# A change to a kernel

A Trainium2 kernel in raw Bass. Each change is traced through the code before it is run; then its result is given, and at the end why.

## The inputs

From the reference program:

~~~python
kernel_name = 'mk_recurrent_d2_jaxref_r8_5c15aa'
~~~

The reference program's inputs, by name, type and shape:

~~~text
L0_attn_hidden_states: float32 [8, 256, 256]
L0_attn_qkv_w: float32 [6144, 256]
L0_attn_out_w: float32 [256, 2048]
L0_attn_gate_w: float32 [2048, 256]
L0_attn_norm_w: float32 [2048]
L0_ffn_weight: int8 [256, 256]
L0_ffn_w_scale: float32 [256, 1]
L0_ffn_bias: float32 [256]
L1_attn_Wq: float32 [256, 256]
L1_attn_bq: float32 [256]
L1_attn_Wk: float32 [256, 256]
L1_attn_bk: float32 [256]
L1_attn_Wv: float32 [256, 256]
L1_attn_bv: float32 [256]
L1_attn_Wo: float32 [256, 256]
L1_attn_bo: float32 [256]
L1_ffn_expert_bias: float32 [8]
L1_ffn_gate_w: float32 [8, 256]
L1_ffn_w1: float32 [8, 128, 256]
L1_ffn_w2: float32 [8, 256, 128]
L1_ffn_w3: float32 [8, 128, 256]
L1_ffn_sw1: float32 [128, 256]
L1_ffn_sw2: float32 [256, 128]
L1_ffn_sw3: float32 [128, 256]
~~~

## The kernel

This version passes the check below. Parts that the changes do not touch are left out, as marked.

~~~python
from contextlib import ExitStack
import concourse.bass as bass
from concourse import mybir
ALU = mybir.AluOpType
ACT = mybir.ActivationFunctionType
AX = mybir.AxisListType
F32 = mybir.dt.float32
F32R = mybir.dt.float32r
F16 = mybir.dt.float16
BF16 = mybir.dt.bfloat16
I8 = mybir.dt.int8
I32 = mybir.dt.int32
U32 = mybir.dt.uint32
P = 128
BATCHES, SEQ, HID = 8, 256, 256
TOK = BATCHES * SEQ
TILES = TOK // P
CH = HID // P
HEADS0, D0 = 32, 64
PAIRS = HEADS0 // 2
GROUP = 512
GROUPS = TOK // GROUP
GT = GROUP // P
COLS = 4 * P
WROW = CH * COLS + HID + 1
STEPS = PAIRS * GROUPS
BODY = 2 * GROUPS
ROUND = 12582912.0
HEADS1, D1 = 16, 16
EXPERTS = 8
EX = EXPERTS + 1
EG = 3
BT = SEQ // P
UNITS = BT * (EX // EG)
def wait(eng, sem, value):
    if isinstance(value, int) and value <= 0:
        return
    eng.wait_ge(sem, value)
def slopes():
    base = 1.0 / 2.0 ** (8.0 / HEADS0)
    factor = 1.0 - 0 / (32 - 1 + 1e-05) + 1e-05
    return [base ** (h + 1.0) * factor for h in range(HEADS0)]
def build(nc, x_d, w0_d, ffn_w_d, ffn_sc_d, ffn_b_d, wqkv1_d, wo1_d, bq_d, bk_d, bv_d, bo_d,
          ebias_d, router_d, w13_d, w2_d, out_d):
    with ExitStack() as keep:
        def ksb(name, shape, dt):
            return keep.enter_context(nc.sbuf_tensor(name, shape, dt))
        bank = [keep.enter_context(nc.psum_tensor(f"bank{i}", [P, 512], F32)) for i in range(8)]
        x = ksb("x", [P, TILES, HID], F32)
        acc = ksb("acc", [P, TILES, HID], F32)
        ssq = ksb("ssq", [P, TOK], F32)
        g16 = ksb("g16", [P, TILES, HID], F16)
        ident = ksb("ident", [P, P], F32)
        identb = ksb("identb", [P, P], BF16)
        with ExitStack() as layer0:
            xn_hi = layer0.enter_context(nc.sbuf_tensor("xn_hi", [P, CH, TOK], F32R))
            xn_lo = layer0.enter_context(nc.sbuf_tensor("xn_lo", [P, CH, TOK], F32R))
            decay = layer0.enter_context(nc.sbuf_tensor("decay", [P, HEADS0, 2 * P], F32))
            norm_and_ffn(nc, bank, x, g16, ident, identb, xn_hi, xn_lo, decay, ssq, acc,
                         x_d, ffn_w_d, ffn_sc_d, ffn_b_d)
            linear_attention(nc, bank, xn_hi, xn_lo, decay, acc, ssq, w0_d)
        layer_one(nc, bank, x, acc, ssq, g16, ident, identb, wqkv1_d, wo1_d, bq_d, bk_d, bv_d, bo_d,
                  ebias_d, router_d, w13_d, w2_d, out_d)
def norm_and_ffn(nc, bank, x, g16, ident, identb, xn_hi, xn_lo, decay, ssq, acc,
                 x_d, ffn_w_d, ffn_sc_d, ffn_b_d):
    with ExitStack() as ctx:
        def sb(name, shape, dt):
            return ctx.enter_context(nc.sbuf_tensor(name, shape, dt))
        def sem(name):
            return ctx.enter_context(nc.semaphore(name))
        xn = sb("xn", [P, TILES, HID], F32)
        qr = sb("qr", [P, TILES, HID], F32)
        q16 = sb("q16", [P, TILES, HID], BF16)
        qT = sb("qT", [P, TILES // 2, CH, SEQ], BF16)
        stats = sb("stats", [P, TILES, 6], F32)
        mv = sb("mv", [P, TILES, 2], F32)
# ... lines 77 to 119 left out
        NG = TILES // 4
        NB = TILES // 2
        @block.sync
        def _(sp):
            xv = x_d.rearrange("(g t p) d -> g p t d", g=NG, p=P)
            for g in range(NG):
                sp.dma_start(x[:, 4 * g:4 * g + 4, :], xv[g]).then_inc(x_in[g], 16)
            sp.dma_start(w8[:], ffn_w_d.rearrange("(c p) n -> p c n", p=P)).then_inc(w_in, 16)
            sp.dma_start(w_sc[:], ffn_sc_d).then_inc(w_in, 16)
            sp.dma_start(bias[:], ffn_b_d).then_inc(w_in, 16)
        @block.gpsimd
        def _(pool):
            pool.memset(half[:], -0.5).then_inc(consts, 1)
            pool.memset(ident[:], 0.0).then_inc(consts, 1)
            pool.memset(identb[:], 0.0).then_inc(consts, 1)
            pool.wait_ge(consts, 3)
            pool.affine_select(out=ident[:], in_=ident[:], compare_op=ALU.not_equal, fill=1.0,
                               base=0, pattern=[[-1, P]], channel_multiplier=1).then_inc(idents, 1)
            pool.affine_select(out=identb[:], in_=identb[:], compare_op=ALU.not_equal, fill=1.0,
                               base=0, pattern=[[-1, P]], channel_multiplier=1).then_inc(idents, 1)
            pool.iota(dist_i[:], pattern=[[1, 2 * P]], base=0, channel_multiplier=-1).then_inc(dist_ready, 1)
            pool.wait_ge(dist_ready, 1)
            pool.tensor_scalar(dist[:], dist_i[:], 0.0, 1.0, ALU.max, ALU.mult).then_inc(dist_ready, 1)
            for g in range(NG):
                pool.wait_ge(var_done, g + 1)
                s = slice(4 * g, 4 * g + 4)
                pool.tensor_tensor(rstd[:, s], var[:, s], half[:, s], ALU.pow).then_inc(rstd_done, 1)
            pool.wait_ge(decay_exp, HEADS0)
            pool.affine_select(out=decay[:, :, 0:P], in_=decay[:, :, 0:P], compare_op=ALU.is_ge, fill=0.0,
                               base=0, pattern=[[0, HEADS0], [1, P]], channel_multiplier=-1)\
                .then_inc(decay_ready, 1)
            pool.memset(ssq[:], 0.0).then_inc(decay_ready, 1)
            pool.memset(acc[:], 0.0).then_inc(decay_ready, 1)
        @block.vector
        def _(dve):
            for g in range(NG):
# ... lines 156 to 161 left out
                dve.wait_ge(mv_done, 4 * g + 4)
                s = slice(4 * g, 4 * g + 4)
                dve.tensor_scalar(var[:, s], mv[:, s, 1], 1e-5, None, ALU.add).then_inc(var_done, 1)
            dve.wait_ge(w_in, 48)
            dve.tensor_copy(wb[:], w8[:].bitcast(I8)).then_inc(wb_done, 1)
            for g in range(NG):
                s = slice(4 * g, 4 * g + 4)
                dve.wait_ge(rstd_done, g + 1)
                for t in range(4 * g, 4 * g + 4):
                    dve.tensor_scalar(xn[:, t, :], x[:, t, :], mv[:, t, 0:1], rstd[:, t:t + 1],
                                      ALU.subtract, ALU.mult).then_inc(xn_done, 1)
                dve.wait_ge(xn_done, 4 * g + 4)
                dve.tensor_reduce(absmax[:, s], xn[:, s, :], AX.X, ALU.max,
                                  apply_absolute_value=True).then_inc(absmax_done, 1)
                dve.wait_ge(absmax_done, g + 1)
                dve.tensor_scalar(in_sc[:, s], absmax[:, s], 1e-7, 1.0 / 127.0, ALU.max, ALU.mult)\
# ... lines 178 to 189 left out
                for b in range(2 * g, 2 * g + 2):
                    dve.wait_ge(hi_done, b + 1)
                    c = slice(b * SEQ, (b + 1) * SEQ)
                    dve.tensor_tensor(xn_lo[:, :, c], bank[b % 2][:].rearrange("p (c n) -> p c n", c=CH),
                                      xn_hi[:, :, c].bitcast(F32), ALU.subtract).then_inc(lo_done, 1)
            for b in range(NB):
                dve.wait_ge(lin_done, b + 1)
# ... lines 197 to 216 left out
        def _(act):
            act.wait_ge(dist_ready, 2)
            for h, s in enumerate(slopes()):
                act.activation(decay[:, h, :], dist[:], ACT.Exp, scale=-float(s)).then_inc(decay_exp, 1)
            def copy_q(b):
                act.wait_ge(qT_done, b + 1)
                act.activation(qT[:, b], bank[2 + b % 2][:, 0:256].bitcast(BF16)
                               .rearrange("p (c n) -> p c n", c=CH), ACT.Copy).then_inc(qT_copied, 1)
            for b in range(NB):
                act.wait_ge(xT_done, b + 1)
                act.activation(xn_hi[:, :, b * SEQ:(b + 1) * SEQ],
                               bank[b % 2][:].rearrange("p (c n) -> p c n", c=CH), ACT.Copy).then_inc(hi_done, 1)
                copy_q(b)
            for b in range(NB):
                act.wait_ge(z_done, 2 * b + 2)
                if b >= 2:
                    act.wait_ge(g_done, b - 1)
                act.activation(sg16[:, b % 2], z16[:, b % 2], ACT.Sigmoid).then_inc(sig_done, 1)
        @block.tensor
        def _(pe):
            pe.wait_ge(idents, 2)
            pe.wait_ge(wb_done, 1)
            def linear(b):
                pe.wait_ge(qT_copied, b + 1)
                if b >= 2:
                    pe.wait_ge(z_step, 2 * b - 2)
                for m in range(2):
                    for c in range(CH):
                        last = pe.matmul(bank[4 + b % 2][:, m * HID:(m + 1) * HID],
                                         qT[:, b, c, m * P:(m + 1) * P], wb[:, c, :],
                                         start=(c == 0), stop=(c == CH - 1))
                last.then_inc(lin_done, 1)
            for b in range(NB):
                pe.wait_ge(xn_done, 2 * b + 2)
                if b >= 2:
                    pe.wait_ge(lo_done, b - 1)
                for m in range(2):
                    for c in range(CH):
                        last = pe.transpose(bank[b % 2][:, c * SEQ + m * P:c * SEQ + (m + 1) * P],
                                            xn[:, 2 * b + m, c * P:(c + 1) * P], ident[:])
                last.then_inc(xT_done, 1)
                pe.wait_ge(q_done, b // 2 + 1)
                if b >= 2:
                    pe.wait_ge(qT_copied, b - 1)
                for m in range(2):
                    for c in range(CH):
                        last = pe.transpose(bank[2 + b % 2][:].bitcast(BF16)[:, c * SEQ + m * P:c * SEQ + (m + 1) * P],
                                            q16[:, 2 * b + m, c * P:(c + 1) * P], identb[:])
                last.then_inc(qT_done, 1)
            for b in range(NB):
                linear(b)
def linear_attention(nc, bank, xn_hi, xn_lo, decay, acc, ssq, w0_d):
    with ExitStack() as ctx:
        def sb(name, shape, dt):
            return ctx.enter_context(nc.sbuf_tensor(name, shape, dt))
        def sem(name):
            return ctx.enter_context(nc.semaphore(name))
        stage = [sb(f"w_stage{i}", [P, WROW], F32) for i in range(2)]
        w_hi = [sb(f"w_hi{i}", [P, CH, COLS], F32R) for i in range(2)]
        w_lo = [sb(f"w_lo{i}", [P, CH, COLS], F32R) for i in range(2)]
        wo = [sb(f"wo{i}", [P, HID], F32) for i in range(2)]
        q = sb("q", [P, 2, GROUP], F32)
        k = sb("k", [P, 2, GROUP], F32)
        v = sb("v", [P, 2, GT, P], F32)
        th = sb("th", [P, 2, GROUP], F32)
        aw = sb("aw", [P, 4, 3 * P], F32)
        gated = sb("gated", [P, GROUP], F32)
        sq = sb("sq", [P, 2, GROUP], F32)
        w_in = [sem(f"w0_in{i}") for i in range(2)]
        w_split = sem("w_split")
        w_hi_done = sem("w_hi_done")
        wo_ready = sem("wo_ready")
        projected = sem("projected")
        activated = sem("activated")
        scored = sem("scored")
        decayed = sem("decayed")
        attended = sem("attended")
        squared = sem("squared")
        ssq_added = sem("ssq_added")
        gated_done = sem("gated_done")
        out_done = sem("out_done")
        acc_done = sem("acc_done")
        block = ctx.enter_context(nc.Block())
        @block.sync
        def _(sp):
            def load(pair, i):
                wait(sp, w_split, pair - 1)
                wait(sp, wo_ready, pair - 1)
                sp.dma_start(stage[i][:], w0_d[pair]).then_inc(w_in[i], 16)
            load(0, 0)
            load(1, 1)
            with sp.Fori(1, PAIRS // 2) as it:
                load(2 * it, 0)
                load(2 * it + 1, 1)
        @block.gpsimd
        def _(pool):
            def split(pair, i):
                pool.wait_ge(w_hi_done, pair + 1)
                wide = stage[i][:, 0:CH * COLS].rearrange("p (c n) -> p c n", c=CH)
                pool.tensor_tensor(w_lo[i][:], wide, w_hi[i][:].bitcast(F32), ALU.subtract).then_inc(w_split, 1)
            def add_squares(t, s):
                pool.wait_ge(squared, t + 1)
                g = s % GROUPS
                wait(pool, ssq_added, t + 1 - GROUPS)
                pool.tensor_tensor(ssq[:, g * GROUP:(g + 1) * GROUP], ssq[:, g * GROUP:(g + 1) * GROUP],
                                   sq[:, s % 2, :], ALU.add).then_inc(ssq_added, 1)
            def steps(it, last=False):
                for s in range(BODY):
                    add_squares(it * BODY + s, s)
                    if s == 0:
                        split(2 * it + 1, 1)
                    if s == GROUPS and not last:
                        split(2 * it + 2, 0)
            split(0, 0)
            steps(0)
            with pool.Fori(1, STEPS // BODY - 1) as it:
                steps(it)
            steps(STEPS // BODY - 1, True)
        @block.scalar
        def _(act):
            def silu(n, s, what, src, dst):
                act.wait_ge(projected, 4 * n + what + 1)
                act.activation(dst, src, ACT.Silu).then_inc(activated, 1)
            def qkv(n, s):
                silu(n, s, 0, bank[0][:], q[:, s % 2, :])
                silu(n, s, 1, bank[1][:], k[:, s % 2, :])
                silu(n, s, 2, bank[0][:], v[:, s % 2].rearrange("p t n -> p (t n)"))
            def gate(n, s):
                act.wait_ge(projected, 4 * n + 4)
                wait(act, gated_done, n - 1)
                act.activation(th[:, s % 2, :], bank[1][:], ACT.Tanh, scale=0.5).then_inc(activated, 1)
            def high_weights(pair, i, turn):
                wait(act, projected, 4 * GROUPS * (pair - 1))
                act.wait_ge(w_in[i], 16 * (turn + 1))
                act.activation(w_hi[i][:], stage[i][:, 0:CH * COLS].rearrange("p (c n) -> p c n", c=CH),
                               ACT.Copy).then_inc(w_hi_done, 1)
            def square(t, s):
                act.wait_ge(attended, t + 1)
                wait(act, ssq_added, t - 1)
                act.activation(sq[:, s % 2, :], bank[4][:], ACT.Square).then_inc(squared, 1)
            def steps(it, last=False):
                for s in range(BODY):
                    t = it * BODY + s
                    more = not (last and s == BODY - 1)
                    if s == 0:
                        high_weights(2 * it + 1, 1, it)
                    if s == GROUPS and not last:
                        high_weights(2 * it + 2, 0, it + 1)
                    if more:
                        qkv(t + 1, s + 1)
                    square(t, s)
                    if more:
                        gate(t + 1, s + 1)
            high_weights(0, 0, 0)
            qkv(0, 0)
            gate(0, 0)
            steps(0)
            with act.Fori(1, STEPS // BODY - 1) as it:
                steps(it)
            steps(STEPS // BODY - 1, True)
        @block.vector
        def _(dve):
            def out_weights(pair, i, turn):
                wait(dve, out_done, 2 * GROUPS * (pair - 1))
                dve.wait_ge(w_in[i], 16 * (turn + 1))
                dve.tensor_scalar(wo[i][:], stage[i][:, CH * COLS:CH * COLS + HID],
                                  stage[i][:, WROW - 1:WROW], 0.5, ALU.mult, ALU.mult).then_inc(wo_ready, 1)
            def decays(t, j, pair):
                dve.wait_ge(scored, 4 * t + j + 1)
                head = 2 * pair + j % 2
                dve.tensor_tensor(aw[:, j, 0:2 * P], bank[2 + j % 2][:, 0:2 * P], decay[:, head, :], ALU.mult)
                dve.tensor_tensor(aw[:, j, 2 * P:3 * P], bank[2 + j % 2][:, 2 * P:3 * P],
                                  decay[:, head, 0:P], ALU.mult).then_inc(decayed, 1)
            def gates(t, s):
                dve.wait_ge(squared, t + 1)
                dve.wait_ge(activated, 4 * t + 4)
                dve.scalar_tensor_tensor(gated[:], th[:, s % 2, :], 1.0, bank[4][:], ALU.add, ALU.mult)\
                    .then_inc(gated_done, 1)
            def accumulate(t, s, u):
                dve.wait_ge(out_done, 2 * t + u + 1)
                wait(dve, acc_done, 2 * (t - GROUPS) + u + 1)
                m = GT * (s % GROUPS) + 2 * u
                part = acc[:, m:m + 2, :].rearrange("p t n -> p (t n)")
                dve.tensor_tensor(part, bank[5 + u][:], part, ALU.add).then_inc(acc_done, 1)
            def steps(it, last=False):
                for s in range(BODY):
                    t = it * BODY + s
                    for j in range(4):
                        decays(t, j, 2 * it + s // GROUPS)
                    gates(t, s)
                    if s == 0:
                        out_weights(2 * it + 1, 1, it)
                    if s == GROUPS and not last:
                        out_weights(2 * it + 2, 0, it + 1)
                    for u in range(2):
                        accumulate(t, s, u)
            out_weights(0, 0, 0)
            steps(0)
            with dve.Fori(1, STEPS // BODY - 1) as it:
                steps(it)
            steps(STEPS // BODY - 1, True)
        @block.tensor
        def _(pe):
            def columns(n, s, what, out):
                i, g = (s // GROUPS) % 2, s % GROUPS
                toks = slice(g * GROUP, (g + 1) * GROUP)
                cols = slice(what * P, (what + 1) * P)
                for c in range(CH):
                    for a, b in ((w_hi, xn_hi), (w_hi, xn_lo), (w_lo, xn_hi)):
                        last = pe.matmul(out, a[i][:, c, cols], b[:, c, toks],
                                         start=(c == 0 and a is w_hi and b is xn_hi),
                                         stop=(c == CH - 1 and a is w_lo))
                last.then_inc(projected, 1)
            def query(n, s, pair):
                pe.wait_ge(w_split, pair + 1)
                wait(pe, activated, 4 * n - 1)
                columns(n, s, 0, bank[0][:])
            def key(n, s):
                wait(pe, activated, 4 * n)
                columns(n, s, 1, bank[1][:])
            def value(n, s):
                i, g = (s // GROUPS) % 2, s % GROUPS
                pe.wait_ge(activated, 4 * n + 1)
                for m in range(GT):
                    toks = slice(g * GROUP + m * P, g * GROUP + (m + 1) * P)
                    for c in range(CH):
                        for a, b in ((xn_hi, w_hi), (xn_hi, w_lo), (xn_lo, w_hi)):
                            last = pe.matmul(bank[0][:, m * P:(m + 1) * P], a[:, c, toks],
                                             b[i][:, c, 2 * P:3 * P],
                                             start=(c == 0 and a is xn_hi and b is w_hi),
                                             stop=(c == CH - 1 and a is xn_lo))
                last.then_inc(projected, 1)
            def gate(n, s):
                pe.wait_ge(activated, 4 * n + 2)
                columns(n, s, 3, bank[1][:])
            def scores(t, s, j):
                pe.wait_ge(activated, 4 * t + 2)
                wait(pe, decayed, 4 * t + j - 1)
                b, r = (j // 2) * SEQ, slice(D0 * (j % 2), D0 * (j % 2 + 1))
                out = bank[2 + j % 2]
                pe.matmul(out[:, 0:2 * P], k[r, s % 2, b:b + P], q[r, s % 2, b:b + SEQ], start=True, stop=True)
                pe.matmul(out[:, 2 * P:3 * P], k[r, s % 2, b + P:b + SEQ], q[r, s % 2, b + P:b + SEQ],
                          start=True, stop=True).then_inc(scored, 1)
            def attend(t, s):
                pe.wait_ge(decayed, 4 * t + 4)
                pe.wait_ge(activated, 4 * t + 3)
                wait(pe, gated_done, t)
                wait(pe, squared, t)
                for b in range(2):
                    for tile in range(2):
                        for h in range(2):
                            r = slice(D0 * h, D0 * (h + 1))
                            cols = aw[:, 2 * b + h, 0:2 * P] if tile == 0 else aw[:, 2 * b + h, 2 * P:3 * P]
                            last = pe.matmul(bank[4][r, b * SEQ + tile * P:(b + 1) * SEQ], v[:, s % 2, 2 * b + tile, r],
                                             cols, start=(tile == 0), stop=(tile == 1))
                last.then_inc(attended, 1)
            def back(t, s, pair):
                i = (s // GROUPS) % 2
                pe.wait_ge(gated_done, t + 1)
                pe.wait_ge(wo_ready, pair + 1)
                for u in range(2):
                    wait(pe, acc_done, 2 * t + u - 1)
                    for m in range(2):
                        toks = slice((2 * u + m) * P, (2 * u + m + 1) * P)
                        last = pe.matmul(bank[5 + u][:, m * HID:(m + 1) * HID], gated[:, toks], wo[i][:],
                                         start=True, stop=True)
                    last.then_inc(out_done, 1)
            def steps(it, last=False):
                for s in range(BODY):
                    t = it * BODY + s
                    more = not (last and s == BODY - 1)
                    scores(t, s, 0)
                    scores(t, s, 1)
                    if more:
                        query(t + 1, s + 1, 2 * it + (s + 1) // GROUPS)
                    scores(t, s, 2)
                    scores(t, s, 3)
                    if more:
                        key(t + 1, s + 1)
                        value(t + 1, s + 1)
                    attend(t, s)
                    if more:
                        gate(t + 1, s + 1)
                    back(t, s, 2 * it + s // GROUPS)
            query(0, 0, 0)
            key(0, 0)
            value(0, 0)
            gate(0, 0)
            steps(0)
            with pe.Fori(1, STEPS // BODY - 1) as it:
                steps(it)
            steps(STEPS // BODY - 1, True)
HEAD_OF_UP = [1, 3, 5, 7, 9, 11]
def transposes_before_head(h):
    return h + sum(a + 1 < h for a in HEAD_OF_UP)
def transposes_before_unit(u):
    return HEAD_OF_UP[u] + 2 + u
TURNS = HEADS1 + UNITS
def layer_one(nc, bank, x, acc, ssq, g16, ident, identb, wqkv_d, wo_d, bq_d, bk_d, bv_d, bo_d,
              ebias_d, router_d, w13_d, w2_d, out_d):
    with ExitStack() as ctx:
        def sb(name, shape, dt):
            return ctx.enter_context(nc.sbuf_tensor(name, shape, dt))
        def sem(name):
            return ctx.enter_context(nc.semaphore(name))
        NE = EX * P
# ... lines 523 to 529 left out
        wqkv_lo = sb("wqkv_lo", [P, CH, 3 * HID], F32R)
        wo = sb("w_out1", [P, CH, HID], F32)
        router = sb("router", [P, CH, EXPERTS], F32)
        router_hi = sb("router_hi", [P, CH, EXPERTS], F32R)
# ... lines 534 to 560 left out
        N_IN = 8
        @block.sync
        def _(sp):
            sp.dma_start(wqkv[:], wqkv_d.rearrange("(c p) n -> p c n", p=P)).then_inc(w_in, 16)
            sp.dma_start(wo[:], wo_d.rearrange("(c p) n -> p c n", p=P)).then_inc(w_in, 16)
            sp.dma_start(router[:], router_d.rearrange("(c p) n -> p c n", p=P)).then_inc(w_in, 16)
            sp.dma_start(bq[:], bq_d).then_inc(w_in, 16)
            sp.dma_start(bk[:], bk_d).then_inc(w_in, 16)
            sp.dma_start(bv[:], bv_d).then_inc(w_in, 16)
            sp.dma_start(bo[:], bo_d).then_inc(w_in, 16)
            sp.dma_start(ebias[:], ebias_d).then_inc(w_in, 16)
            sp.dma_start(w2[:], w2_d.rearrange("e p n -> p e n")).then_inc(w13_in, 16)
            sp.wait_ge(branch_done, 4)
            sp.dma_start(acc[:].rearrange("p t n -> p (t n)")[:, 0:2 * NE], w13_d[0:P, :]).then_inc(w13_in, 16)
            sp.wait_ge(x1_done, 4)
            sp.dma_start(branch[:].rearrange("p t n -> p (t n)")[:, 0:2 * NE], w13_d[P:2 * P, :]).then_inc(w13_in, 16)
        @block.gpsimd
        def _(pool):
            pool.memset(half[:], -0.5).then_inc(consts, 1)
            pool.memset(causal[:], 0.0).then_inc(consts, 1)
            pool.iota(row_i[:], pattern=[[0, 2]], base=0, channel_multiplier=1).then_inc(consts, 1)
            pool.iota(number[:], pattern=[[1, EXPERTS]], base=0, channel_multiplier=0).then_inc(consts, 1)
            pool.wait_ge(consts, 4)
            pool.affine_select(out=causal[:], in_=causal[:], compare_op=ALU.is_ge, fill=-1e30,
                               base=0, pattern=[[-1, P]], channel_multiplier=1).then_inc(consts, 1)
            pool.wait_ge(ms_done, 1)
            pool.tensor_tensor(rms[:], ms[:], half[:], ALU.pow).then_inc(rms_done, 1)
            for g in range(4):
                s = slice(4 * g, 4 * g + 4)
                pool.wait_ge(branch_done, g + 1)
                pool.tensor_tensor(x[:, s, :], x[:, s, :], branch[:, s, :], ALU.add).then_inc(x1_done, 1)
        @block.vector
        def _(dve):
            dve.memset(ones[:], 1.0).then_inc(ones_done, 1)
            dve.wait_ge(ms_sum, 1)
            dve.tensor_scalar(ms[:], bank[7][:, 0:TILES], 1.0 / (HEADS0 * D0), 1e-5, ALU.mult, ALU.add)\
                .then_inc(ms_done, 1)
            dve.wait_ge(rms_done, 1)
            for t in range(TILES):
                last = dve.scalar_tensor_tensor(branch[:, t, :], acc[:, t, :], rms[:, t:t + 1], g16[:, t, :],
                                                ALU.mult, ALU.mult)
                if t % 4 == 3:
                    last.then_inc(branch_done, 1)
            dve.wait_ge(consts, 5)
            dve.tensor_scalar(row_i[:, 0:2], row_i[:, 0:2], 4, 1, ALU.logical_shift_right, ALU.bitwise_and)\
                .then_inc(consts, 1)
            dve.wait_ge(consts, 6)
            dve.tensor_scalar(par[:, 1:2], row_i[:, 1:2], 0.25, None, ALU.mult).then_inc(consts, 1)
            dve.tensor_scalar(par[:, 0:1], row_i[:, 0:1], -0.25, 0.25, ALU.mult, ALU.add).then_inc(consts, 1)
            dve.tensor_copy(numberf[:], number[:]).then_inc(consts, 1)
            dve.wait_ge(w_in, 16 * N_IN)
            dve.wait_ge(hi_copied, 2)
            dve.tensor_tensor(wqkv_lo[:], wqkv[:], wqkv_hi[:].bitcast(F32), ALU.subtract).then_inc(split_done, 1)
            dve.tensor_tensor(router_lo[:], router[:], router_hi[:].bitcast(F32), ALU.subtract).then_inc(split_done, 1)
            for c, src in enumerate((acc, branch)):
                dve.wait_ge(hi_copied, 3 + c)
                dve.tensor_tensor(w13_lo[:, c, :], src[:].rearrange("p t n -> p (t n)")[:, 0:2 * NE],
                                  w13_hi[:, c, :].bitcast(F32), ALU.subtract).then_inc(split_done, 1)
        @block.scalar
        def _(act):
            act.wait_ge(w_in, 16 * N_IN)
            act.activation(wqkv_hi[:], wqkv[:], ACT.Copy).then_inc(hi_copied, 1)
            act.activation(router_hi[:], router[:], ACT.Copy).then_inc(hi_copied, 1)
            act.wait_ge(w13_in, 48)
            for c, src in enumerate((acc, branch)):
                act.activation(w13_hi[:, c, :], src[:].rearrange("p t n -> p (t n)")[:, 0:2 * NE], ACT.Copy)\
                    .then_inc(hi_copied, 1)
        @block.tensor
        def _(pe):
            pe.wait_ge(ones_done, 1)
            for t in range(TILES):
                last = pe.matmul(bank[7][:, t:t + 1], ssq[:, t * P:(t + 1) * P], ones[:], start=True, stop=True)
            last.then_inc(ms_sum, 1)
        prepare.close()
        batches(nc, ctx, bank, x, ident, identb, wqkv_hi, wqkv_lo, wo, router_hi, router_lo, w13_hi, w13_lo,
                w2, bq, bk, bv, bo, ebias, par, causal, numberf, half, out_d)
def batches(nc, ctx, bank, x, ident, identb, wqkv_hi, wqkv_lo, wo, router_hi, router_lo, w13_hi, w13_lo,
            w2, bq, bk, bv, bo, ebias, par, causal, numberf, half, out_d):
    def sb(name, shape, dt):
        return ctx.enter_context(nc.sbuf_tensor(name, shape, dt))
    def sem(name):
        return ctx.enter_context(nc.semaphore(name))
    NE = EX * P
    GE = EG * P
# ... lines 645 to 649 left out
    xn = sb("xn1", [P, BT, HID], F32)
    xh = sb("xh", [P, CH, SEQ], F32R)
    xl = sb("xl", [P, CH, SEQ], F32R)
    bqm = sb("bqm", [P, 2, CH], F32)
    qm = sb("qm", [P, 2, CH, SEQ], F32)
    kT = sb("kT", [P, CH, SEQ], F32)
    vg = sb("vg", [P, BT, HEADS1, D1 + 1], F32)
    nmax = sb("nmax", [P, HEADS1, BT], F32)
# ... lines 658 to 660 left out
    on = sb("on", [P, BT, HID], F32)
    oT = sb("oT", [P, CH, SEQ], F32)
    s1 = sb("s1", [P, BT, HID], F32)
    en = sb("en", [P, BT, EXPERTS], F32)
# ... lines 665 to 724 left out
    ROUTE = 13
    def program(eng, body):
        body(0)
        with eng.Fori(1, BATCHES) as b:
            body(b)
    @block.sync
    def _(sp):
        def body(b):
            sp.wait_ge(xo_done, b + 1)
            sp.dma_start(out_d.rearrange("(b t p) d -> b p t d", b=BATCHES, p=P)[b], xo[:]).then_inc(stored, 16)
        program(sp, body)
        sp.wait_ge(stored, 16 * BATCHES)
    @block.gpsimd
    def _(pool):
        def body(b):
            pool.wait_ge(var_done, b + 1)
            pool.tensor_tensor(rstd[:], var[:], half[:, 0:BT], ALU.pow).then_inc(rstd_done, 1)
            pool.wait_ge(prod_done, b + 1)
            wait(pool, stored, 16 * b)
            pool.tensor_tensor(xo[:], x[:, 2 * b:2 * b + 2, :] if isinstance(b, int) else
                               x[:, bass.ds(2 * b, 2), :],
                               prod[:].rearrange("p (t n) -> p t n", t=BT), ALU.add).then_inc(xo_done, 1)
        program(pool, body)
    @block.vector
    def _(dve):
# ... lines 750 to 754 left out
        def head_max(b, h):
            dve.wait_ge(scored, HEADS1 * b + h + 1)
            dve.tensor_reduce(nmax[:, h, 0:1], bank[2 + h % 2][:, 0:P], AX.X, ALU.max, negate=True)
            dve.tensor_reduce(nmax[:, h, 1:2], bank[2 + h % 2][:, P:3 * P], AX.X, ALU.max, negate=True)\
                .then_inc(max_done, 1)
        def copy_turn(b, h):
            n = TURNS * b + transposes_before_head(h)
            dve.wait_ge(turned, n + 1)
            dve.tensor_copy(probT[:, h % 2, :], bank[4][:, 0:3 * P]).then_inc(turn_copied, 1)
        def normalise(b, f):
            sums = bank[5][:, 0:BT * 8 * (D1 + 1)].rearrange("p (t h d) -> p t h d", t=BT, h=8)
            dve.wait_ge(pv_done, 2 * b + f + 1)
            dve.reciprocal(rsum[:, f], sums[:, :, :, D1]).then_inc(rec_done, 1)
            dve.wait_ge(rec_done, 2 * b + f + 1)
            for t in range(BT):
                last = dve.tensor_tensor(on[:, t, f * 8 * D1:(f + 1) * 8 * D1].rearrange("p (h d) -> p h d", h=8),
                                         sums[:, t, :, 0:D1],
                                         rsum[:, f, t, :].rearrange("p (h o) -> p h o", o=1).to_broadcast([P, 8, D1]),
                                         ALU.mult)
            last.then_inc(norm_done, 1)
        def hidden(b, u):
            t, g = u // (UNITS // BT), u % (UNITS // BT)
            dve.wait_ge(tanh_done, UNITS * b + u + 1)
            dve.scalar_tensor_tensor(tu[:], th[:], 1.0, bank[6][:, 0:GE], ALU.add, ALU.mult).then_inc(tu_done, 1)
            dve.wait_ge(tu_done, UNITS * b + u + 1)
            for e in range(EG):
                c = slice(e * P, (e + 1) * P)
                last = dve.scalar_tensor_tensor(hh[:, c], tu[:, c], half_s2[:, t, g * EG + e:g * EG + e + 1],
                                                bank[7][:, c], ALU.mult, ALU.mult)
            last.then_inc(h_done, 1)
        def router_scores(b):
            r0 = ROUTE * b
            def link(n):
                dve.wait_ge(route, r0 + n)
# ... lines 789 to 819 left out
        def body(b):
            tile = (lambda m: x[:, 2 * b + m, :]) if isinstance(b, int) else \
                (lambda m: x[:, bass.ds(2 * b + m, 1), :].rearrange("p o n -> p (o n)"))
            for m in range(BT):
                dve.bn_stats(stats[:, m, :], tile(m)).then_inc(stats_done, 1)
            for m in range(BT):
                if m == 0:
# ... lines 827 to 832 left out
            for m in range(BT):
                dve.tensor_scalar(xn[:, m, :], tile(m), mv[:, m, 0:1], rstd[:, m:m + 1],
                                  ALU.subtract, ALU.mult).then_inc(xn_done, 1)
            dve.wait_ge(hi_done, b + 1)
            dve.tensor_tensor(xl[:].rearrange("p c n -> p (c n)"), bank[0][:],
                              xh[:].bitcast(F32).rearrange("p c n -> p (c n)"), ALU.subtract).then_inc(lo_done, 1)
            dve.wait_ge(q_proj, b + 1)
            for m in range(2):
# ... lines 841 to 867 left out
            dve.wait_ge(s1_done, b + 1)
            wait(dve, xo_done, b)
            dve.wait_ge(gy_done, b + 1)
            dve.scalar_tensor_tensor(prod[:], s1[:].rearrange("p t n -> p (t n)"), 0.5, gy[:],
# ... lines 872 to 874 left out
    def _(act):
        def exps(b, h):
            act.wait_ge(max_done, HEADS1 * b + h + 1)
            wait(act, turned, TURNS * b + transposes_before_head(h - 2) + 1 if h >= 2 else TURNS * b)
            act.activation(prob[:, h % 2, 0:P], bank[2 + h % 2][:, 0:P], ACT.Exp, bias=nmax[:, h, 0:1])
            act.activation(prob[:, h % 2, P:3 * P], bank[2 + h % 2][:, P:3 * P], ACT.Exp,
                           bias=nmax[:, h, 1:2]).then_inc(exp_done, 1)
        def tanhs(b, u):
            t, g = u // (UNITS // BT), u % (UNITS // BT)
            act.wait_ge(up_done, UNITS * b + u + 1)
            act.wait_ge(route, ROUTE * b + ROUTE)
            wait(act, tu_done, UNITS * b + u)
            for e in range(EG):
                c = slice(e * P, (e + 1) * P)
                last = act.activation(th[:, c], bank[6][:, c], ACT.Tanh,
                                      scale=half_s[:, t, g * EG + e:g * EG + e + 1])
            last.then_inc(tanh_done, 1)
        def copy_hidden(b, u):
            t, g = u // (UNITS // BT), u % (UNITS // BT)
            n = TURNS * b + transposes_before_unit(u)
            act.wait_ge(turned, n + 1)
            act.activation(hT[:, t, g * EG:(g + 1) * EG, :].rearrange("p e n -> p (e n)"), bank[4][:, 0:GE],
                           ACT.Copy).then_inc(turn_copied, 1)
        def body(b):
            act.wait_ge(xT_done, b + 1)
            act.activation(xh[:].rearrange("p c n -> p (c n)"), bank[0][:], ACT.Copy).then_inc(hi_done, 1)
            act.wait_ge(k_proj, b + 1)
            for c in range(CH):
                last = act.activation(kT[:, c, :], bank[0][:, c * SEQ:(c + 1) * SEQ], ACT.Identity,
                                      bias=bk[:, c:c + 1])
            last.then_inc(k_done, 1)
            act.wait_ge(r_proj, b + 1)
            act.activation(en[:].rearrange("p t e -> p (t e)"), bank[0][:, 0:BT * EXPERTS], ACT.Exp, scale=-1.0)\
                .then_inc(r_exp, 1)
            exps(b, 0)
            for h in range(HEADS1):
                if h + 1 < HEADS1:
                    exps(b, h + 1)
                if h in HEAD_OF_UP:
                    tanhs(b, HEAD_OF_UP.index(h))
                if h - 1 in HEAD_OF_UP:
                    copy_hidden(b, HEAD_OF_UP.index(h - 1))
            act.wait_ge(y_done, b + 1)
            act.activation(thy[:], bank[1][:], ACT.Tanh, scale=0.5).then_inc(thy_done, 1)
            act.wait_ge(oT_done, b + 1)
            act.activation(oT[:].rearrange("p c n -> p (c n)"), bank[0][:], ACT.Copy).then_inc(oT_copied, 1)
        program(act, body)
    @block.tensor
    def _(pe):
        pe.wait_ge(once, 4)
        def three(out, a_hi, a_lo, b_hi, b_lo, first, last):
            pe.matmul(out, a_hi, b_hi, start=first, stop=False)
            pe.matmul(out, a_hi, b_lo, start=False, stop=False)
            return pe.matmul(out, a_lo, b_hi, start=False, stop=last)
        def columns(out, off):
            for f in range(CH):
                w = slice(off + f * P, off + (f + 1) * P)
                for c in range(CH):
                    last = three(out[:, f * SEQ:(f + 1) * SEQ], wqkv_hi[:, c, w], wqkv_lo[:, c, w],
                                 xh[:, c, :], xl[:, c, :], c == 0, c == CH - 1)
            return last
        def scores(b, h):
            wait(pe, exp_done, HEADS1 * b + h - 1)
            c, r = h // 8, slice(32 * (h % 8 // 2), 32 * (h % 8 // 2) + 32)
            out = bank[2 + h % 2]
            for o, keys, queries in ((0, 0, 0), (2 * P, P, P)):
                pe.matmul(out[:, o:o + P], qm[r, h % 2, c, queries:queries + P], kT[r, c, keys:keys + P],
                          start=True, stop=False)
                pe.matmul(out[:, o:o + P], identb[:], causal[:], start=False, stop=True)
            pe.matmul(out[:, P:2 * P], qm[r, h % 2, c, P:SEQ], kT[r, c, 0:P],
                      start=True, stop=True).then_inc(scored, 1)
        def turn(b, h):
            n = TURNS * b + transposes_before_head(h)
            pe.wait_ge(exp_done, HEADS1 * b + h + 1)
            wait(pe, turn_copied, n)
            for i in range(3):
                last = pe.transpose(bank[4][:, i * P:(i + 1) * P], prob[:, h % 2, i * P:(i + 1) * P], ident[:])
            last.then_inc(turned, 1)
        def product(b, h):
            n = TURNS * b + transposes_before_head(h)
            pe.wait_ge(turn_copied, n + 1)
            if h % 8 == 0:
                wait(pe, norm_done, 2 * b + h // 8)
            f = h // 8
            for t, i, j in ((0, 0, 0), (1, 1, 0), (1, 2, 1)):
                o = (t * 8 + h % 8) * (D1 + 1)
                last = pe.matmul(bank[5][:, o:o + D1 + 1], probT[:, h % 2, i * P:(i + 1) * P], vg[:, j, h, :],
                                 start=(i < 2), stop=(i != 1))
            if h % 8 == 7:
                last.then_inc(pv_done, 1)
        def up(b, u):
            t, g = u // (UNITS // BT), u % (UNITS // BT)
            wait(pe, h_done, UNITS * b + u)
            for i in range(2):
                w = slice(i * NE + g * GE, i * NE + (g + 1) * GE)
                for c in range(CH):
                    s = slice(t * P, (t + 1) * P)
                    last = three(bank[6 + i][:, 0:GE], xh[:, c, s], xl[:, c, s], w13_hi[:, c, w], w13_lo[:, c, w],
                                 c == 0, c == CH - 1)
            last.then_inc(up_done, 1)
        def turn_hidden(b, u):
            n = TURNS * b + transposes_before_unit(u)
            pe.wait_ge(h_done, UNITS * b + u + 1)
            pe.wait_ge(turn_copied, n)
            for e in range(EG):
                last = pe.transpose(bank[4][:, e * P:(e + 1) * P], hh[:, e * P:(e + 1) * P], ident[:])
            last.then_inc(turned, 1)
        def body(b):
            pe.wait_ge(xn_done, BT * b + BT)
            wait(pe, oT_copied, b)
            for m in range(BT):
                for c in range(CH):
# ... lines 987 to 989 left out
            pe.wait_ge(lo_done, b + 1)
            wait(pe, s1_done, b)
            columns(bank[1], 0).then_inc(q_proj, 1)
            columns(bank[0], HID).then_inc(k_proj, 1)
            pe.wait_ge(q_done, b + 1)
            for t in range(BT):
# ... lines 996 to 1040 left out
def kernel(**inputs):
# ... lines 1042 to 1045 left out
    def rows(name):
        v = a[name].reshape(1, -1)
        return np.broadcast_to(v, (P, v.shape[1]))
# ... lines 1049 to 1075 left out
    for name, v in arrays.items():
        v = np.ascontiguousarray(v)
        given[f"in_{name}"] = v
        args.append(nc.dram_tensor(f"in_{name}", v.shape, mybir.dt.from_np(v.dtype), kind="ExternalInput").ap())
    args.append(nc.dram_tensor("out_0", (TOK, HID), F32, kind="ExternalOutput").ap())
# ... lines 1081 to 1084 left out
~~~

## The check

Each version is built for the chip and then run in the instruction-level simulator with its race detector on. The run must end, and the outputs must be finite and agree with the reference within bounds. A version can fail by a data race, a semaphore race, a deadlock, NaN or inf, wrong values, a read of memory that it has not written, or a refusal by the build. The simulator fills memory that was never written with NaN and refuses most reads of bytes that still belong to an earlier tile. The race detector takes semaphore waits and drains, with what follows from them, as order. Queue order serves between TensorE's matmuls and transposes, except in the row-tile case below; on another engine it does not order a compute instruction's write after an earlier compute instruction's read, whatever the distance. It also counts as data races, when nothing orders them, two engines on one PSUM bank and 32-partition quadrant, reads included; two matmuls from different row tiles of one tiling mode into one bank and quadrant; and two Pool instructions in which different Q7 cores both read or both write the same 16 partitions, the cores being counted from each operand's start partition. A wait on an engine's compute instruction covers its earlier compute instructions. Most reads of SBUF or PSUM bytes last written under another tensor's name are refused, padding included.

## Change 1, to the kernel above

~~~diff
--- before.py
+++ after.py
@@ -58,7 +58,7 @@
             decay = layer0.enter_context(nc.sbuf_tensor("decay", [P, HEADS0, 2 * P], F32))
             norm_and_ffn(nc, bank, x, g16, ident, identb, xn_hi, xn_lo, decay, ssq, acc,
                          x_d, ffn_w_d, ffn_sc_d, ffn_b_d)
-            linear_attention(nc, bank, xn_hi, xn_lo, decay, acc, ssq, w0_d)
+            linear_attention(nc, bank, ident, xn_hi, xn_lo, decay, acc, ssq, w0_d)
         layer_one(nc, bank, x, acc, ssq, g16, ident, identb, wqkv1_d, wo1_d, bq_d, bk_d, bv_d, bo_d,
                   ebias_d, router_d, w13_d, w2_d, out_d)
 def norm_and_ffn(nc, bank, x, g16, ident, identb, xn_hi, xn_lo, decay, ssq, acc,
@@ -265,7 +265,7 @@
                 last.then_inc(qT_done, 1)
             for b in range(NB):
                 linear(b)
-def linear_attention(nc, bank, xn_hi, xn_lo, decay, acc, ssq, w0_d):
+def linear_attention(nc, bank, ident, xn_hi, xn_lo, decay, acc, ssq, w0_d):
     with ExitStack() as ctx:
         def sb(name, shape, dt):
             return ctx.enter_context(nc.sbuf_tensor(name, shape, dt))
@@ -275,12 +275,17 @@
         w_hi = [sb(f"w_hi{i}", [P, CH, COLS], F32R) for i in range(2)]
         w_lo = [sb(f"w_lo{i}", [P, CH, COLS], F32R) for i in range(2)]
         wo = [sb(f"wo{i}", [P, HID], F32) for i in range(2)]
+        wo_hi = [sb(f"wo_hi{i}", [P, HID], F32R) for i in range(2)]
+        wo_lo = [sb(f"wo_lo{i}", [P, HID], F32R) for i in range(2)]
         q = sb("q", [P, 2, GROUP], F32)
         k = sb("k", [P, 2, GROUP], F32)
-        v = sb("v", [P, 2, GT, P], F32)
+        vT = sb("vT", [P, GROUP], F32)
+        v = sb("v", [P, GT, P], F32)
         th = sb("th", [P, 2, GROUP], F32)
         aw = sb("aw", [P, 4, 3 * P], F32)
         gated = sb("gated", [P, GROUP], F32)
+        gated_hi = sb("gated_hi", [P, 2, GROUP], F32R)
+        gated_lo = sb("gated_lo", [P, 2, GROUP], F32R)
         sq = sb("sq", [P, 2, GROUP], F32)
         w_in = [sem(f"w0_in{i}") for i in range(2)]
         w_split = sem("w_split")
@@ -294,6 +299,12 @@
         squared = sem("squared")
         ssq_added = sem("ssq_added")
         gated_done = sem("gated_done")
+        gated_high = sem("gated_high")
+        gated_split = sem("gated_split")
+        wo_high = sem("wo_high")
+        wo_split = sem("wo_split")
+        v_turned = sem("v_turned")
+        v_copied = sem("v_copied")
         out_done = sem("out_done")
         acc_done = sem("acc_done")
         block = ctx.enter_context(nc.Block())
@@ -314,6 +325,14 @@
                 pool.wait_ge(w_hi_done, pair + 1)
                 wide = stage[i][:, 0:CH * COLS].rearrange("p (c n) -> p c n", c=CH)
                 pool.tensor_tensor(w_lo[i][:], wide, w_hi[i][:].bitcast(F32), ALU.subtract).then_inc(w_split, 1)
+            def split_out_weights(pair, i):
+                pool.wait_ge(wo_high, pair + 1)
+                pool.tensor_tensor(wo_lo[i][:], wo[i][:], wo_hi[i][:].bitcast(F32), ALU.subtract)\
+                    .then_inc(wo_split, 1)
+            def split_gated(t, s):
+                pool.wait_ge(gated_high, t + 1)
+                pool.tensor_tensor(gated_lo[:, s % 2, :], gated[:], gated_hi[:, s % 2, :].bitcast(F32),
+                                   ALU.subtract).then_inc(gated_split, 1)
             def add_squares(t, s):
                 pool.wait_ge(squared, t + 1)
                 g = s % GROUPS
@@ -323,11 +342,17 @@
             def steps(it, last=False):
                 for s in range(BODY):
                     add_squares(it * BODY + s, s)
+                    split_gated(it * BODY + s, s)
                     if s == 0:
                         split(2 * it + 1, 1)
+                    if s == 1:
+                        split_out_weights(2 * it + 1, 1)
                     if s == GROUPS and not last:
                         split(2 * it + 2, 0)
+                    if s == GROUPS + 1 and not last:
+                        split_out_weights(2 * it + 2, 0)
             split(0, 0)
+            split_out_weights(0, 0)
             steps(0)
             with pool.Fori(1, STEPS // BODY - 1) as it:
                 steps(it)
@@ -340,7 +365,7 @@
             def qkv(n, s):
                 silu(n, s, 0, bank[0][:], q[:, s % 2, :])
                 silu(n, s, 1, bank[1][:], k[:, s % 2, :])
-                silu(n, s, 2, bank[0][:], v[:, s % 2].rearrange("p t n -> p (t n)"))
+                silu(n, s, 2, bank[0][:], vT[:])
             def gate(n, s):
                 act.wait_ge(projected, 4 * n + 4)
                 wait(act, gated_done, n - 1)
@@ -350,6 +375,14 @@
                 act.wait_ge(w_in[i], 16 * (turn + 1))
                 act.activation(w_hi[i][:], stage[i][:, 0:CH * COLS].rearrange("p (c n) -> p c n", c=CH),
                                ACT.Copy).then_inc(w_hi_done, 1)
+            def high_out_weights(pair, i):
+                act.wait_ge(wo_ready, pair + 1)
+                wait(act, out_done, 2 * GROUPS * (pair - 1))
+                act.activation(wo_hi[i][:], wo[i][:], ACT.Copy).then_inc(wo_high, 1)
+            def high_gated(t, s):
+                act.wait_ge(gated_done, t + 1)
+                wait(act, out_done, 2 * t - 2)
+                act.activation(gated_hi[:, s % 2, :], gated[:], ACT.Copy).then_inc(gated_high, 1)
             def square(t, s):
                 act.wait_ge(attended, t + 1)
                 wait(act, ssq_added, t - 1)
@@ -367,7 +400,13 @@
                     square(t, s)
                     if more:
                         gate(t + 1, s + 1)
+                    high_gated(t, s)
+                    if s == 0:
+                        high_out_weights(2 * it + 1, 1)
+                    if s == GROUPS and not last:
+                        high_out_weights(2 * it + 2, 0)
             high_weights(0, 0, 0)
+            high_out_weights(0, 0)
             qkv(0, 0)
             gate(0, 0)
             steps(0)
@@ -377,7 +416,7 @@
         @block.vector
         def _(dve):
             def out_weights(pair, i, turn):
-                wait(dve, out_done, 2 * GROUPS * (pair - 1))
+                wait(dve, wo_split, pair - 1)
                 dve.wait_ge(w_in[i], 16 * (turn + 1))
                 dve.tensor_scalar(wo[i][:], stage[i][:, CH * COLS:CH * COLS + HID],
                                   stage[i][:, WROW - 1:WROW], 0.5, ALU.mult, ALU.mult).then_inc(wo_ready, 1)
@@ -387,9 +426,13 @@
                 dve.tensor_tensor(aw[:, j, 0:2 * P], bank[2 + j % 2][:, 0:2 * P], decay[:, head, :], ALU.mult)
                 dve.tensor_tensor(aw[:, j, 2 * P:3 * P], bank[2 + j % 2][:, 2 * P:3 * P],
                                   decay[:, head, 0:P], ALU.mult).then_inc(decayed, 1)
+            def copy_v(n):
+                dve.wait_ge(v_turned, n + 1)
+                dve.tensor_copy(v[:].rearrange("p t n -> p (t n)"), bank[7][:]).then_inc(v_copied, 1)
             def gates(t, s):
                 dve.wait_ge(squared, t + 1)
                 dve.wait_ge(activated, 4 * t + 4)
+                wait(dve, gated_split, t)
                 dve.scalar_tensor_tensor(gated[:], th[:, s % 2, :], 1.0, bank[4][:], ALU.add, ALU.mult)\
                     .then_inc(gated_done, 1)
             def accumulate(t, s, u):
@@ -403,18 +446,24 @@
                     t = it * BODY + s
                     for j in range(4):
                         decays(t, j, 2 * it + s // GROUPS)
+                    for u in range(2):
+                        if s or not isinstance(it, int) or it:
+                            accumulate(t - 1, s + BODY - 1, u)
                     gates(t, s)
+                    if not (last and s == BODY - 1):
+                        copy_v(t + 1)
                     if s == 0:
                         out_weights(2 * it + 1, 1, it)
                     if s == GROUPS and not last:
                         out_weights(2 * it + 2, 0, it + 1)
-                    for u in range(2):
-                        accumulate(t, s, u)
             out_weights(0, 0, 0)
+            copy_v(0)
             steps(0)
             with dve.Fori(1, STEPS // BODY - 1) as it:
                 steps(it)
             steps(STEPS // BODY - 1, True)
+            for u in range(2):
+                accumulate(STEPS - 1, BODY - 1, u)
         @block.tensor
         def _(pe):
             def columns(n, s, what, out):
@@ -435,17 +484,14 @@
                 wait(pe, activated, 4 * n)
                 columns(n, s, 1, bank[1][:])
             def value(n, s):
-                i, g = (s // GROUPS) % 2, s % GROUPS
                 pe.wait_ge(activated, 4 * n + 1)
+                columns(n, s, 2, bank[0][:])
+            def turn_value(n):
+                pe.wait_ge(activated, 4 * n + 3)
+                wait(pe, v_copied, n)
                 for m in range(GT):
-                    toks = slice(g * GROUP + m * P, g * GROUP + (m + 1) * P)
-                    for c in range(CH):
-                        for a, b in ((xn_hi, w_hi), (xn_hi, w_lo), (xn_lo, w_hi)):
-                            last = pe.matmul(bank[0][:, m * P:(m + 1) * P], a[:, c, toks],
-                                             b[i][:, c, 2 * P:3 * P],
-                                             start=(c == 0 and a is xn_hi and b is w_hi),
-                                             stop=(c == CH - 1 and a is xn_lo))
-                last.then_inc(projected, 1)
+                    last = pe.transpose(bank[7][:, m * P:(m + 1) * P], vT[:, m * P:(m + 1) * P], ident[:])
+                last.then_inc(v_turned, 1)
             def gate(n, s):
                 pe.wait_ge(activated, 4 * n + 2)
                 columns(n, s, 3, bank[1][:])
@@ -459,7 +505,7 @@
                           start=True, stop=True).then_inc(scored, 1)
             def attend(t, s):
                 pe.wait_ge(decayed, 4 * t + 4)
-                pe.wait_ge(activated, 4 * t + 3)
+                pe.wait_ge(v_copied, t + 1)
                 wait(pe, gated_done, t)
                 wait(pe, squared, t)
                 for b in range(2):
@@ -467,19 +513,20 @@
                         for h in range(2):
                             r = slice(D0 * h, D0 * (h + 1))
                             cols = aw[:, 2 * b + h, 0:2 * P] if tile == 0 else aw[:, 2 * b + h, 2 * P:3 * P]
-                            last = pe.matmul(bank[4][r, b * SEQ + tile * P:(b + 1) * SEQ], v[:, s % 2, 2 * b + tile, r],
+                            last = pe.matmul(bank[4][r, b * SEQ + tile * P:(b + 1) * SEQ], v[:, 2 * b + tile, r],
                                              cols, start=(tile == 0), stop=(tile == 1))
                 last.then_inc(attended, 1)
             def back(t, s, pair):
                 i = (s // GROUPS) % 2
-                pe.wait_ge(gated_done, t + 1)
-                pe.wait_ge(wo_ready, pair + 1)
+                pe.wait_ge(gated_split, t + 1)
+                pe.wait_ge(wo_split, pair + 1)
                 for u in range(2):
                     wait(pe, acc_done, 2 * t + u - 1)
                     for m in range(2):
                         toks = slice((2 * u + m) * P, (2 * u + m + 1) * P)
-                        last = pe.matmul(bank[5 + u][:, m * HID:(m + 1) * HID], gated[:, toks], wo[i][:],
-                                         start=True, stop=True)
+                        for a, b in ((gated_hi, wo_hi), (gated_hi, wo_lo), (gated_lo, wo_hi)):
+                            last = pe.matmul(bank[5 + u][:, m * HID:(m + 1) * HID], a[:, s % 2, toks], b[i][:],
+                                             start=(a is gated_hi and b is wo_hi), stop=(a is gated_lo))
                     last.then_inc(out_done, 1)
             def steps(it, last=False):
                 for s in range(BODY):
@@ -487,6 +534,8 @@
                     more = not (last and s == BODY - 1)
                     scores(t, s, 0)
                     scores(t, s, 1)
+                    if s or not isinstance(it, int) or it:
+                        back(t - 1, s + BODY - 1, 2 * it + (s - 1) // GROUPS)
                     if more:
                         query(t + 1, s + 1, 2 * it + (s + 1) // GROUPS)
                     scores(t, s, 2)
@@ -496,16 +545,18 @@
                         value(t + 1, s + 1)
                     attend(t, s)
                     if more:
+                        turn_value(t + 1)
                         gate(t + 1, s + 1)
-                    back(t, s, 2 * it + s // GROUPS)
             query(0, 0, 0)
             key(0, 0)
             value(0, 0)
+            turn_value(0)
             gate(0, 0)
             steps(0)
             with pe.Fori(1, STEPS // BODY - 1) as it:
                 steps(it)
             steps(STEPS // BODY - 1, True)
+            back(STEPS - 1, BODY - 1, PAIRS - 1)
 HEAD_OF_UP = [1, 3, 5, 7, 9, 11]
 def transposes_before_head(h):
     return h + sum(a + 1 < h for a in HEAD_OF_UP)
~~~

### Trace

1. Hunks in order.
- `linear_attention` gains `ident` as an argument.
- New SBUF: `wo_hi`/`wo_lo` x2, `vT`, `gated_hi`/`gated_lo` (two halves each). `v` loses its double buffer.
- Six new semaphores: `gated_high`, `gated_split`, `wo_high`, `wo_split`, `v_turned`, `v_copied`.
- Pool gains `split_out_weights` and `split_gated`.
- ACT writes the value silu to `vT`, and gains `high_out_weights` and `high_gated`.
- DVE: `out_weights` waits on `wo_split`, `copy_v` reads bank 7, `gates` waits on `gated_split`, and `accumulate` runs one step late with a tail after the loop.
- PE: `value` uses `columns`, `turn_value` transposes into bank 7, `attend` waits on `v_copied`, and `back` takes three F32R products one step late, with a tail.

2. Space. Held outside: 49920 bytes, plus 65536 for `xn_hi`, `xn_lo`, `decay`. The old locals are 57352. The growth is 4096 (wo parts) + 8192 (gated parts) + 2048 (`vT`) - 2048 (`v`) = 12288. The total is 185096 per partition against about 212992 usable, so there is room.

3. Value layout. `columns(n, s, 2, bank[0][:])` has weights stationary and tokens moving, so bank 0 holds features by 512 tokens. `vT` is [P, 512]. `turn_value` transposes each 128-token block, giving tokens by features, and `copy_v` fills `v[:, m, :]`. `attend` reads `v[:, 2 * b + tile, r]`, tokens on partitions, as before. Input, identity and output are all F32. `ident` keeps its name and was written in the earlier block.

4. Can `vT` be overwritten while PE still reads it? The silu for n waits `projected >= 4n+3`, incremented by `value(n)`. PE order is value(t+1), attend(t), turn_value(t+1), gate(t+1), then value(t+2) a step later. The `value(n)` matmuls follow `turn_value(n-1)`, and the Trainium skill says TensorE matmuls start and complete in program order. That wait therefore covers the old reader.

5. Single-buffered `v` and bank 7. `copy_v(t+1)` waits `v_turned >= t+2`, and that transpose follows `attend(t)` on PE, so old `v` is done with. `turn_value(n)` waits `v_copied >= n`, so copy n-1 has left bank 7. `attend(t)` waits `v_copied >= t+1`, which also implies the dropped `activated >= 4t+3`, since the transpose waited on it. At n=0 the first wait vanishes and nothing has used bank 7 in this block.

6. `gated` now has ACT and Pool as readers. `gates(t)` waits `gated_split >= t`; split t-1 waited `gated_high >= t`, so both readers are finished. `high_gated(t)` waits `out_done >= 2t-2`, meaning backs 0..t-2 are complete, and t-2 is the last reader of half t%2. Pool's write of `gated_lo` inherits this through `gated_high`. For t=0 and 1 the halves are fresh and the wait is skipped. `back` reads both halves behind `gated_split >= t+1`.

7. Out weights. `out_weights(pair)` waits `wo_split >= pair-1`, so pair-2 has been split and, through `wo_high`, read by ACT. PE no longer reads `wo`, so dropping the `out_done` wait there loses nothing. ACT's `high_out_weights(pair)` waits `out_done >= 8(pair-1)`. Pair 2 needs 8, which is steps 0..3, exactly the users of pair 0. Pool's `wo_lo` write follows `wo_high`. `back` waits `wo_split >= pair+1`.

8. Delayed indices. At s=0 in trip it, `back(t-1, 7, 2*it - 1)`: i = (7//4)%2 = 1, parity 1, pair 2it-1, all correct for step 8it-1. At s=1: argument 8, i=0, parity 0, pair 2it. At s=4: argument 11, i=0, pair 2it. At s=5: argument 12, i=1, pair 2it+1. The tail is `back(63, 7, 15)`: half 1, i=1. In `accumulate`, s+7 modulo 4 gives s-1 modulo 4. The guard skips only it=0, s=0; trip 7 is a nonzero int and runs it. All 64 steps are covered once.

9. Banks 5 and 6. `back(t)` waits `acc_done >= 2t+u-1`, which counts `accumulate(t-1, u)`. At t=1, u=0 it needs 1: accumulate(0,0), placed in DVE step 1 after the decays. That `back(1)` sits in PE step 2, so it is reachable. Each half-bank takes three matmuls with start only on hi·hi. The second m starts after the first group ended; by the skill a start clears bits of the bank and not data, so the first half's sums remain.

10. Does the delayed `back` close a cycle? PE step t: scores 0,1; back(t-1); query(t+1); scores 2,3; and so on. `back(t-1)` needs split t-1, from ACT `high_gated(t-1)`, the end of ACT step t-1 apart from weights, which needs `gates(t-1)` in DVE step t-1. That in turn needs `square(t-1)`, ACT `gate(t-1)` and `accumulate(t-2)`, the last from PE step t-1. All lie earlier. ACT `gate(t)` before `high_gated(t-1)` needs PE `gate(t)`, which PE issued in step t-1 after `attend(t-1)` and `turn_value(t)`. No link leads forward.

11. Weight chain in a middle trip. At s=0 DVE `out_weights(2it+1)` follows `copy_v(t+1)`, whose transpose needs only `attend(t)` and the silu already issued. ACT `high_out_weights(2it+1)` then needs `out_done >= 16it`, met by `back(8it-1)` in PE step 8it. Pool splits at s=1, and PE first needs it for `back(8it+4)` in step 8it+5. At s=4 the need is 16it+8, `back(8it+3)`, in that same PE step before query. Pool splits at s=5, and the use is in the next trip's step 1.

12. Prologue. DVE `out_weights(0,0,0)`, ACT `high_out_weights(0,0)`, Pool `split_out_weights(0,0)` after `split(0,0)`: each needs only loaded stage 0. PE `turn_value(0)` needs `activated >= 3`, which ACT reaches before its gate; DVE `copy_v(0)` then follows.

13. Legality and remaining order. Pool touches only SBUF, always from partition 0. `copy_v` has one PSUM input. F32R operands are paired with F32R and written as F32R by ACT Copy or Pool subtract, as with `w_hi`/`w_lo`. Write-after-write of `gated`, `v`, `wo`, `gated_hi` and `gated_lo` runs through the waits above. The row-tiled scores keep banks 2 and 3; the newly interposed `back` uses 5 and 6. Each new semaphore has one incrementing engine.

14. Values. The output product loses only lo·lo, the same split used for the projections, so the error stays near fp32 level; the change of value orientation leaves the products the same.

15. Weighing. No place was followed to a fault. The riskiest new access is the single `v` written by `copy_v(t+1)` while `attend(t)` may read it; `dve.wait_ge(v_turned, n + 1)`, with the transpose queued after `attend`, closes it. Next is the delayed `back` against `gated_hi` reuse, closed by `wait(act, out_done, 2 * t - 2)`. The forecast is that the version passes, with a small residue for numeric bounds and unprinted lines.

Verdict before the run: it passes the check (chance of passing: 88 in 100).

### Result

The version passed the check.

## Why change 1 passed

A near version deadlocked:

~~~text
DeadlockException: Deadlock detected!
simulate(): machine quiescent with 38 timeline(s) still parked — deadlock:
  core 0 I-1372: parked on SemWait { wait: SyncWait { sync_type: semaphore, id: 140, ant_name: Some("squared"), wait_mode: sem_ge_imm, wait_value: Some(1), wait_reg: None }, receive_overhead_ns: 11 }
  core 0 I-2235: parked on SemWait { wait: SyncWait { sync_type: semaphore, id: 136, ant_name: Some("activated"), wait_mode: sem_ge_imm, wait_value: Some(5), wait_reg: None }, receive_overhead_ns: 29 }
[cut]
~~~

From that version to this one:

~~~diff
--- before.py
+++ after.py
@@ -346,7 +346,9 @@
                     if s == 0:
                         split(2 * it + 1, 1)
+                    if s == 1:
                         split_out_weights(2 * it + 1, 1)
                     if s == GROUPS and not last:
                         split(2 * it + 2, 0)
+                    if s == GROUPS + 1 and not last:
                         split_out_weights(2 * it + 2, 0)
             split(0, 0)
@@ -392,8 +394,6 @@
                     if s == 0:
                         high_weights(2 * it + 1, 1, it)
-                        high_out_weights(2 * it + 1, 1)
                     if s == GROUPS and not last:
                         high_weights(2 * it + 2, 0, it + 1)
-                        high_out_weights(2 * it + 2, 0)
                     if more:
                         qkv(t + 1, s + 1)
@@ -402,4 +402,8 @@
                         gate(t + 1, s + 1)
                     high_gated(t, s)
+                    if s == 0:
+                        high_out_weights(2 * it + 1, 1)
+                    if s == GROUPS and not last:
+                        high_out_weights(2 * it + 2, 0)
             high_weights(0, 0, 0)
             high_out_weights(0, 0)
~~~

The weak point is where ACT waits for the out weights. `high_out_weights(2 * it + 1, 1)` waits `act.wait_ge(wo_ready, pair + 1)`. DVE calls `out_weights` only after `gates(t, s)`, which waits `dve.wait_ge(squared, t + 1)`, and after `copy_v(t + 1)`. Both need later ACT work of the same step: `square(t, s)` and the value silu of `qkv(t + 1, s + 1)`.

In the near version the call stood before `qkv`. In step 0 ACT waits for `wo_ready` 2, DVE waits in `gates` for `squared` 1, and `square(0, 0)` is queued behind ACT's wait. The rule comes from the code: a wait placed ahead of the increment that it depends on, on one in-order engine, never ends. The message fits. `squared` at 1 is likely DVE's `gates` or Pool's `add_squares`. `activated` at 5 matches `value` at n = 1, `4 * n + 1`, with 4 silus and gates counted in the prologue. The cut message does not show ACT's own wait.

This version places the call after `square`, `gate` and `high_gated(t, s)`, so every ACT increment that DVE needs is already issued. Pool's split moves to `s == 1` and `s == GROUPS + 1`; whether that half was needed was not run.

On a chip. No chip run of this version is shown, and a pass in the simulator leaves that open.

The trace in hindsight. The forecast was right. Steps 10 and 11 decided it: step 10 orders `gates` after `square`, and step 11 has the weight chain follow "the silu already issued". Step 11 does not say that ACT's call must stand behind `square` and `qkv`, the order the near version broke, and step 15 ranks `v` and `gated_hi` as the riskiest places instead.

Step 12 is false in "each needs only loaded stage 0": only DVE's `out_weights(0, 0, 0)` waits on `w_in`; ACT waits for `wo_ready` 1 and Pool for `wo_high` 1. The chain still ends.

The recounts of space, 185096 bytes, and of the delayed indices hold. The pass settles, in the simulator, the doubt of step 15 on numeric bounds.

To carry over. When a change adds a wait on an in-order engine for another engine's result, list what that other engine must wait for first, and check that this engine's own increments among them are issued before the new wait.
